# A change to a kernel

A Trainium2 kernel in raw Bass. Each change is traced through the code before it is run; then its result is given, and at the end why.

## The inputs

The reference program's inputs, by name, type and shape:

~~~text
L0_attn_x: float32 [2, 2048, 256]
L0_attn_ln_g: float32 [256]
L0_attn_ln_b: float32 [256]
L0_attn_W_in: float32 [256, 1024]
L0_attn_conv_w: float32 [512, 1, 4]
L0_attn_conv_b: float32 [512]
L0_attn_W_b: float32 [512, 16]
L0_attn_W_c: float32 [512, 16]
L0_attn_W_delta: float32 [512, 512]
L0_attn_b_delta: float32 [512]
L0_attn_log_A: float32 [512, 16]
L0_attn_Dp: float32 [512]
L0_attn_W_out: float32 [512, 256]
L0_ffn_rW1: float32 [256, 512]
L0_ffn_rb1: float32 [512]
L0_ffn_rW2: float32 [512, 4]
L0_ffn_rb2: float32 [4]
L0_ffn_We1: float32 [4, 256, 1024]
L0_ffn_be1: float32 [4, 1024]
L0_ffn_We2: float32 [4, 1024, 256]
L0_ffn_be2: float32 [4, 256]
L1_attn_Wq: float32 [256, 256]
L1_attn_bq: float32 [256]
L1_attn_Wk: float32 [256, 256]
L1_attn_bk: float32 [256]
L1_attn_Wv: float32 [256, 256]
L1_attn_bv: float32 [256]
L1_attn_Wo: float32 [256, 256]
L1_attn_bo: float32 [256]
L1_attn_Wqs: float32 [3, 16]
L1_attn_bqs: float32 [3]
L1_attn_Wks: float32 [3, 16]
L1_attn_bks: float32 [3]
L1_attn_Wvs: float32 [3, 16]
L1_attn_bvs: float32 [3]
L1_attn_temp: float32 []
L1_ffn_W1: float32 [256, 1024]
L1_ffn_b1: float32 [1024]
L1_ffn_W2: float32 [1024, 256]
L1_ffn_b2: float32 [256]
~~~

## The kernel

This version passes the check below. Parts that the changes do not touch are left out, as marked.

~~~python
from contextlib import ExitStack
import numpy as np
import concourse.bass as bass
from concourse import mybir
F32 = mybir.dt.float32
BF16 = mybir.dt.bfloat16
I32 = mybir.dt.int32
ALU = mybir.AluOpType
ACT = mybir.ActivationFunctionType
AX = mybir.AxisListType
P = 128
B, L, D = 2, 2048, 256
TOK = B * L
CH = 512
NCH = TOK // CH
CB = L // CH
TT = CH // P
# ... lines 18 to 22 left out
NE = 4
RB = 2 * D // P
HB = 4 * D // P
NH = 16
HD = D // NH
C3 = 3
# ... lines 29 to 34 stand in the diff
        engine.wait_ge(semaphore, value)
def wait_alone(engine, passed, semaphore, value):
    at_least(engine, semaphore, value)
    engine.sem_inc(passed, 1)
def layer_norm(nc, dve, steps, c, src, dst, tmp, passed):
    done = [0]
    def step(last, alone=False):
        last.then_inc(steps, 1)
        done[0] += 1
        if alone:
            wait_alone(dve, passed, steps, c * LN_STEPS + done[0])
        else:
            dve.wait_ge(steps, c * LN_STEPS + done[0])
    stats, mv, ve, half, seed, r, t = tmp
    n = src.shape[1]
    for i in range(n):
        last = nc.vector.bn_stats(stats[:, i, :], src[:, i, :])
    step(last, alone=True)
    for i in range(n):
        last = nc.vector.bn_aggr(mv[:, i, :], stats[:, i, :])
    step(last)
    step(nc.vector.tensor_scalar(ve, mv[:, :, 1], EPS, None, ALU.add))
    step(nc.vector.tensor_scalar(half, ve, -0.5, None, ALU.mult))
    step(nc.vector.tensor_scalar(seed, ve.bitcast(I32), 1, None, ALU.logical_shift_right))
    step(nc.vector.tensor_scalar(r.bitcast(I32), seed, -1.0, float(RSQRT_SEED), ALU.mult, ALU.add))
    for _ in range(3):
        step(nc.vector.tensor_tensor(t, r, r, ALU.mult))
        step(nc.vector.tensor_tensor(t, t, half, ALU.mult))
        step(nc.vector.scalar_tensor_tensor(r, t, 1.5, r, ALU.add, ALU.mult))
    for i in range(n):
        last = nc.vector.tensor_scalar(dst[:, i, :], src[:, i, :], mv[:, i, 0:1], r[:, i:i + 1],
# ... lines 66 to 71 stand in the diff
            sb(name + "_seed", [P, TT], I32)[:], sb(name + "_r", [P, TT])[:],
            sb(name + "_t", [P, TT])[:])
SLOT_OF_DOWN = [7, 8, 9, 10, 11, 12, 15, 16]
DOWN_BANK = [4, 5, 4, 5, 4, 4, 5, 4]
DOWN_AFTER = [None, None, 0, 1, 2, 4, 3, 5]
SLOT_OF_UP = [6, 7, 8, 9, 10, 11, 13, 14]
C_RING = 2
def mamba_moe_qkv(nc, a, scr, chunks=NCH):
    with ExitStack() as ctx:
        def sb(name, shape, dt=F32):
            return ctx.enter_context(nc.sbuf_tensor(name, shape, dt))
# ... lines 83 to 90 left out
        cols = sb("cols", [P, a["cols"].shape[1]])
        neg_a = sb("neg_a", [P, NS * DB])
        r_w1 = sb("r_w1", [P, KD, RB * P])
        r_w2 = sb("r_w2", [P, RB, NE])
        r_b2 = sb("r_b2", [P, NE])
        e_w1 = sb("e_w1", [P, 2, KD, HB * P])
        e_w2 = sb("e_w2", [P, 2, HB, D])
        e_b2 = sb("e_b2", [NE, D])
# ... lines 99 to 107 left out
        xn_tok = sb("xn_tok", [P, TT, D])
# ... lines 109 to 125 left out
        x1_tok = sb("x1_tok", [P, TT, D])
        x2_tok = sb("x2_tok", [P, TT, D])
        x1T = sb("x1T", [P, KD, CH])
        lg = sb("lg", [P, TT, NE])
        lmax = sb("lmax", [P, TT])
        lexp = sb("lexp", [P, TT, NE])
        prob = sb("prob", [P, TT, NE])
        beats = sb("beats", [P, NE, TT, NE])
        rank = sb("rank", [P, TT, NE])
        cw = sb("cw", [P, TT, NE])
        cwT = sb("cwT", [NE, TT, P])
        hid = sb("hid", [P, HB, CH])
        rh = hid[:, 0:RB, :]
        x2T = x1T
        vT = hid[:, 0:2, :]
        v_tok = hid[:, 6:8, :].rearrange("p a (s n) -> p (a s) n", n=D)
        q_f = sb("q_f", [P, KD, CH])
        k_f = sb("k_f", [P, KD, CH])
        bc_rest = q_f[0:6 * NS, 0, :]
        bc_mid = q_f[0:6 * NS, 1, :].bitcast(BF16)[:, 0:CH]
        cr = soft[0:CX, 0:2, :]
        kb_f = cr[0:NH, 1, :]
        xc = hid[0:CX, 4:6, :]
        parts = sb("parts", [P, 3, KD, CH], BF16)
        kb_parts = sb("kb_parts", [NH, 3, CH], BF16)
        ln_tmp = ln_buffers(sb, "ln")
        ps = ctx.enter_context(nc.psum_tensor("ps1", [P, 8, CH], F32))
        names = """w_mamba w_moe setup_dve x_loaded residual_loaded ln0_steps xn_turned xnT_ready xbr_mm xbr_copied
            tap_ready conv_steps halo_put xb_ready z_mm gate_ready delta_mm bc_mm bc_copied pre_ready abs_ready
            soft_ready delta_ready du_ready bc_steps b_mm c_stored decay_ready bx_ready h_ready state_kept
# ... lines 156 to 162 stand in the diff
        c_loaded = [sem(f"c_loaded{i}") for i in range(C_RING)]
        w1_loaded = [sem("w1_loaded0"), sem("w1_loaded1")]
        w2_loaded = [sem("w2_loaded0"), sem("w2_loaded1")]
        order = [("router", i) for i in range(RB)] + [("logits", 0)]
        order += [("up", 0, i) for i in range(HB)] + [("cwT", i) for i in range(2)]
        order += [("up", 1, i) for i in range(HB)] + [("base", i) for i in range(2)]
# ... lines 169 to 195 left out
        def inside(c):
            return not isinstance(c, int) or 0 <= c < chunks
# ... lines 198 to 205 left out
        W_MAMBA = 16 * len(mamba_loads)
        W_MOE = 16 * (len(moe_loads) + len(moe_rows))
        @block.sync
        def _(sp):
            def load_x(c):
                at_least(sp, s["xn_turned"], c)
# ... lines 212 to 218 stand in the diff
                at_least(sp, s["hc_ready"], c * NS + n - C_RING + 1)
                sp.dma_start(c_sb[:, n % C_RING, :], scr["c"][bass.ds(c * NS + n, 1), :].partition_broadcast(P))\
                    .then_inc(c_loaded[n % C_RING], 16)
            def store_c(c):
                sp.wait_ge(s["bc_copied"], c + 1)
                sp.dma_start(scr["c"][bass.ds(c * NS, NS), :], bc_f[NS:2 * NS, :]).then_inc(s["c_stored"], 16)
            def load_w1(c, e):
                if e >= 2:
                    wait_full(sp, c, ("up", e - 2, HB - 1))
                elif not isinstance(c, int) or c > 0:
                    wait_full(sp, c - 1, ("up", e + 2, HB - 1))
                sp.dma_start(e_w1[:, e % 2], a["e_w1"][:, e]).then_inc(w1_loaded[e % 2], 16)
            def load_w2(c, e):
                at_least(sp, s["down_mm"], c * 2 * NE + 2 * (e - 2) + 2)
# ... lines 233 to 239 stand in the diff
                tok = bass.ds(c * CH, CH)
                for pair in range(2):
                    wait_read(sp, c, ("v_tok", pair))
                    sp.sem_inc(s["passed_sp"], 1)
                sp.dma_start(scr["v"][tok, :].rearrange("(s p) n -> p s n", p=P), v_tok)\
                    .then_inc(s["v_stored"], 16)
            def store_parts(c, i, name):
                wait_alone(sp, s["passed_sp"], s["parts_steps"], c * 8 + 4 * i + 4)
                for m in range(KD):
                    rows = bass.ds((c // CB) * D + m * P, P)
                    sp.dma_start(scr[name][rows, bass.ds(c % CB, 1), :, :].rearrange("p o i t -> p (o i) t"),
                                 parts[:, :, m, :]).then_inc(s[name + "_stored"], 16)
            def store_kb(c):
                wait_alone(sp, s["passed_sp"], s["kb_steps"], c * 5 + 5)
                sp.dma_start(scr["kb"][bass.ds((c // CB) * NH, NH), bass.ds(c % CB, 1), :, :]
                             .rearrange("p o i t -> p (o i) t"), kb_parts[:]).then_inc(s["kb_stored"], 16)
            def iteration(i):
                f, m, q = i + 1, i - 1, i - 2
                for n in range(NS):
                    if inside(i) and n + 2 < NS:
                        load_c(i, n + 2)
                    if n == 1 and inside(m):
                        load_w2(m, 1)
                    if n == 2 and inside(m):
                        load_residual(m)
                    if n == 2 and inside(q):
                        store_x2(q)
                    if n == 4 and inside(q):
                        store_v(q)
                    if n == 7 and inside(i + 2):
                        load_x(i + 2)
                    if n == 8 and inside(q):
                        store_parts(q, 0, "q")
                    if n in (8, 10) and inside(m):
# ... lines 274 to 286 left out
                    if n == 15 and inside(f):
                        wait_alone(sp, s["passed_sp"], s["c_stored"], 16 * (f + 1))
# ... lines 289 to 299 left out
            for t, src in moe_rows:
                sp.dma_start(t, src.partition_broadcast(P)).then_inc(s["w_moe"], 16)
# ... lines 302 to 308 left out
        def _(pe):
            mm = nc.tensor.matmul
            def broadcast(c, n):
                if n == 0:
                    pe.wait_ge(s["bc_steps"], c * 5 + 5)
                at_least(pe, s["bx_ready"], 2 * (c * NS + n - 1))
# ... lines 315 to 321 stand in the diff
                        last = nc.tensor.transpose(ps[:, 4 + k, i * P:(i + 1) * P],
                                                   xn_tok[:, i, k * P:(k + 1) * P], ident[:])
                last.then_inc(s["xn_turned"], 1)
            def project_x(c, blocks):
                for e in blocks:
                    if e < 2:
# ... lines 328 to 361 left out
            def project_out(c):
                pe.wait_ge(s["g_ready"], c + 1)
                at_least(pe, s["abs_ready"], (c + 2) * DB if not isinstance(c, int) or c + 2 <= chunks
                         else chunks * DB)
                at_least(pe, s["down_read"], c * 2 * NE)
                for i in (2, 3, 0, 1):
                    o = ps[:, 4 + i // 2, (i % 2) * D:(i % 2 + 1) * D]
                    for m in range(DB):
                        last = mm(o, g[:, m, i * P:(i + 1) * P], w_out[:, m, :],
# ... lines 371 to 377 stand in the diff
                                                   x1_tok[:, i, k * P:(k + 1) * P], ident[:])
                last.then_inc(s["x1_turned"], 1)
            def router(c):
                pe.wait_ge(s["x1T_ready"], c + 1)
                for i in range(RB):
# ... lines 383 to 389 left out
                for i in range(TT):
                    for k in range(RB):
                        last = mm(bank(("logits", 0))[:, i * NE:(i + 1) * NE],
# ... lines 393 to 395 left out
            def turn_weights(c):
                pe.wait_ge(s["router_steps"], c * 8 + 8)
                for j in range(2):
                    wait_free(pe, c, ("cwT", j))
                    for i in range(2):
                        last = nc.tensor.transpose(bank(("cwT", j))[0:NE, i * P:(i + 1) * P],
# ... lines 402 to 420 left out
            def down(c, e, pair):
# ... lines 422 to 429 left out
                if DOWN_AFTER[at] is not None:
                    pe.wait_ge(s["down_read"], c * 2 * NE + DOWN_AFTER[at] + 1)
# ... lines 432 to 434 left out
                for i in range(2):
                    for k in range(HB):
                        last = mm(ps[:, DOWN_BANK[at], i * D:(i + 1) * D],
                                  hid[:, k, (2 * pair + i) * P:(2 * pair + i + 1) * P],
                                  e_w2[:, e % 2, k, :], start=k == 0, stop=k == HB - 1)
                last.then_inc(s["down_mm"], 1)
            def project(c, key, w, rhs, rows=P):
                wait_free(pe, c, key)
                for k in range(KD):
                    last = mm(bank(key)[0:rows], w[:, k, :], rhs[:, k, :],
# ... lines 445 to 451 stand in the diff
                        last = nc.tensor.transpose(bank(("x2T", k))[:, i * P:(i + 1) * P],
                                                   x2_tok[:, i, k * P:(k + 1) * P], ident[:])
                    full(last, ("x2T", k))
            def project_v(c):
                wait_read(pe, c, ("x2T", 0))
# ... lines 457 to 481 left out
            def add_keys(c, i):
# ... lines 483 to 489 left out
                at_least(pe, s["down_read"], (c + 1) * 2 * NE)
# ... lines 491 to 493 left out
            def key_bias(c, i):
                pe.wait_ge(s["kadd_read"], (c + 1) * KD)
                if inside(i - 1):
                    pe.wait_ge(s["down_read"], (i - 1) * 2 * NE + 1)
                pe.sem_inc(s["passed_pe"], 1)
                mm(ps[0:NH, 4, :], bqs[:], cr[:, 0, :], start=True, stop=True).then_inc(s["kb_mm"], 1)
            def iteration(i):
# ... lines 501 to 503 left out
                for n in range(NS):
                    if n == 0 and inside(q):
                        down(q, NE - 1, 1)
# ... lines 507 to 532 left out
                    if n == 12 and inside(f):
                        if inside(m):
                            pe.wait_ge(s["down_read"], m * 2 * NE + 4)
# ... lines 536 to 540 left out
                    if inside(m):
# ... lines 542 to 544 left out
                        for j in range(2 * NE):
# ... lines 546 to 553 left out
                    if n in (13, 14) and inside(f):
                        if n == 13 and inside(m):
                            pe.wait_ge(s["down_read"], m * 2 * NE + 6)
                        project_delta(f, 2 * (n - 13) + 1)
                    if n == 8 and inside(q):
                        key_bias(q, i)
                    if inside(i) and n + 2 < NS:
                        broadcast(i, n + 2)
                    if inside(f) and n + 2 >= NS:
                        broadcast(f, n + 2 - NS)
            pe.wait_ge(s["w_mamba"], W_MAMBA)
            pe.wait_ge(s["setup_dve"], 6)
            iterations(pe, iteration)
        @block.scalar
        def _(act):
            fn = nc.scalar.activation
            def decays(c, n):
                for m in range(DB):
                    if n == 0 and m == 0:
                        act.wait_ge(s["delta_ready"], (c + 1) * 2)
                    at_least(act, s["h_ready"], (c * NS + n - 2) * DB + m + 1)
                    fn(decay[:, n % 2, m, :], delta[:, m, :], ACT.Exp,
                       scale=neg_a[:, n * DB + m:n * DB + m + 1]).then_inc(s["decay_ready"], 1)
            def y_begin(c):
                at_least(act, s["g_ready"], c)
                act.wait_ge(s["xb_ready"], (c + 1) * DB)
                for m in range(DB):
                    fn(y[:, m, :], xb[:, m, :], ACT.Copy, scale=col("d_skip", m)).then_inc(s["y_begun"], 1)
# ... lines 582 to 586 left out
            def copy_xn(c):
                act.wait_ge(s["xn_turned"], c + 1)
                at_least(act, s["z_mm"], c * DB)
                for k in range(KD):
                    fn(xnT[:, k, :], ps[:, 4 + k, :], ACT.Identity, scale=col("ln_g", k), bias=col("ln_b", k))\
                        .then_inc(s["xnT_ready"], 1)
            def copy_x(c, blocks):
# ... lines 594 to 596 left out
                for e in blocks:
                    act.wait_ge(s["xbr_mm"], c * DB + e + 1)
                    fn(x_br[:, e, TAPS - 1:], ps[:, 4 + e % 2, :], ACT.Copy).then_inc(s["xbr_copied"], 1)
                    fn(xb[:, e, :], ps[:, 4 + e % 2, :], ACT.Identity, scale=col("conv_w", (TAPS - 1) * DB + e),
# ... lines 601 to 610 left out
            def copy_delta(c, m):
# ... lines 612 to 616 left out
                src = ps[:, 5 - m % 2, :]
                fn(pre[:, m, :], src, ACT.Identity, bias=col("b_delta", m)).then_inc(s["pre_ready"], 1)
                fn(soft[:, m, :], src, ACT.Abs, bias=col("b_delta", m)).then_inc(s["abs_ready"], 1)
            def softplus(c):
                act.wait_ge(s["abs_ready"], (c + 1) * DB)
                for i in range(2):
                    half = slice(2 * i, 2 * i + 2)
                    fn(soft[:, half], soft[:, half], ACT.Exp, scale=-1.0).then_inc(s["soft_ready"], 1)
# ... lines 625 to 631 left out
            def gelu(c, key, dst, bias):
                wait_full(act, c, key)
                read(fn(dst, bank(key), ACT.Gelu, bias=bias), key)
# ... lines 635 to 641 left out
            def ups(c, e, half):
# ... lines 643 to 646 left out
                for i in range(4 * half, 4 * half + 4):
                    gelu(c, ("up", e, i), hid[:, i, :], col("e_b1", e * HB + i))
            def copy_v(c):
                at_least(act, s["down_mm"], (c + 1) * 2 * NE)
# ... lines 651 to 656 left out
            def copy_qk(c):
# ... lines 658 to 662 left out
                for j, (name, dst) in enumerate((("q", q_f), ("k", k_f))):
                    at_least(act, s["parts_steps"], 8 * c - 4 + 4 * j)
                    for m in range(KD):
                        wait_full(act, c, (name, m))
                        read(fn(dst[:, m, :], bank((name, m)), ACT.Identity,
                                bias=col("b" + name, m)), (name, m))
            def copy_cross(c):
                act.wait_ge(s["delta_ready"], 2 * (c + 3) if not isinstance(c, int) else 2 * min(c + 3, chunks))
                for i in range(4):
                    wait_full(act, c, ("cross", i))
                    dst = cr[:, i // 2, :] if i % 2 == 0 else xc[:, i // 2, :]
                    read(fn(dst, bank(("cross", i))[0:CX], ACT.Identity, bias=xcols[:, i:i + 1]), ("cross", i))
            def scale_bias(c):
                act.wait_ge(s["kb_mm"], c + 1)
                act.wait_ge(s["cross_steps"], c * 3 + 3)
                fn(kb_f, ps[0:NH, 4, :], ACT.Copy, scale=temp[0:NH, :]).then_inc(s["kb_scaled"], 1)
            def iteration(i):
# ... lines 680 to 682 left out
                for n in range(NS):
# ... lines 684 to 719 left out
                    if inside(m):
                        for j in range(2 * NE):
                            if n == SLOT_OF_UP[j]:
                                ups(m, j // 2, j % 2)
                    if n in (13, 14) and inside(f):
                        copy_delta(f, 2 * (n - 13) + 1)
                    if n == 8 and inside(q):
                        scale_bias(q)
                    if n == 15 and inside(f):
                        softplus(f)
            act.wait_ge(s["w_mamba"], W_MAMBA)
            fn(neg_a[:], neg_a[:], ACT.Exp).then_inc(s["neg_ready"], 1)
            act.wait_ge(s["setup_dve"], 6)
            iterations(act, iteration)
# ... lines 734 to 743 stand in the diff
                dve.wait_ge(s["delta_ready"], 2 * c)
                v.tensor_scalar(x_br[:, :, 0:TAPS - 1], x_br[:, :, CH:], keep, None, ALU.mult)\
                    .then_inc(s["halo_put"], 1)
            def conv(c, pair):
                for tap in range(TAPS - 1):
                    for j in range(2):
# ... lines 750 to 757 left out
                        v.scalar_tensor_tensor(xb[:, e, :], x_br[:, e, tap:tap + CH], col("conv_w", tap * DB + e),
                                               xb[:, e, :], ALU.mult, ALU.add).then_inc(s["conv_steps"], 1)
            def split_bc(c):
# ... lines 761 to 766 left out
                v.tensor_tensor(bc_rest, bc_f[:], bc3[:], ALU.subtract).then_inc(steps, 1)
# ... lines 768 to 771 left out
                v.tensor_tensor(bc3[4 * NS:, :], bc_rest[4 * NS:, :], bc_mid[4 * NS:, :],
                                ALU.subtract).then_inc(steps, 1)
            def deltas(c):
                at_least(dve, s["decay_ready"], c * NS * DB)
                for i in range(2):
# ... lines 777 to 780 left out
                    v.scalar_tensor_tensor(delta[:, half], pre[:, half], 0.0, soft[:, half],
                                           ALU.max, ALU.add).then_inc(s["delta_ready"], 1)
                at_least(dve, s["bx_ready"], c * NS * 2)
                for i in range(2):
                    half = slice(2 * i, 2 * i + 2)
                    dve.wait_ge(s["delta_ready"], c * 2 + i + 1)
                    v.tensor_tensor(du[:, half], delta[:, half], xb[:, half], ALU.mult)\
                        .then_inc(s["du_ready"], 1)
            def b_times(c, n, half):
# ... lines 790 to 794 left out
                v.tensor_tensor(ps[:, 0:2, :], du[:, 2 * half:2 * half + 2],
                                ps[:, 2 + n % 2:3 + n % 2, :].to_broadcast([P, 2, CH]), ALU.mult)\
                    .then_inc(s["bx_ready"], 1)
            def scans(c, n, half):
                if half == 0:
                    at_least(dve, s["y_added"], c * NS + n - 1)
                for m in (2 * half, 2 * half + 1):
# ... lines 802 to 804 left out
                    v.tensor_tensor_scan(h[:, n % 2, m, :], decay[:, n % 2, m, :], ps[:, m % 2, :],
                                         state[:, n, m:m + 1], ALU.mult, ALU.add)\
                        .then_inc(s["h_ready"], 1)
            def keep_state(c, n):
                keep = cols[:, bass.ds(COL_AT["keep"] + c + 1, 1)]
                dve.wait_ge(s["h_ready"], (c * NS + n + 1) * DB)
                v.tensor_tensor(state[:, n, :], h[:, n % 2, :, CH - 1], keep.to_broadcast([P, DB]), ALU.mult)\
                    .then_inc(s["state_kept"], 1)
            def gated(c):
# ... lines 814 to 828 stand in the diff
                read(v.tensor_tensor(lg[:], bank(("logits", 0))[:, 0:TT * NE].rearrange("p (s e) -> p s e", e=NE),
                                     r_b2[:].unsqueeze(1).to_broadcast([P, TT, NE]), ALU.add), ("logits", 0))
                wait_read(dve, c, ("logits", 0))
                v.tensor_reduce(lmax[:], lg[:], AX.X, ALU.max).then_inc(steps, 1)
                dve.wait_ge(steps, c * 8 + 1)
                v.tensor_tensor(lg[:], lg[:], lmax[:].unsqueeze(2).to_broadcast([P, TT, NE]),
                                ALU.subtract).then_inc(steps, 1)
            def weigh(c):
                steps = s["router_steps"]
                dve.wait_ge(s["lexp_ready"], c + 1)
                v.tensor_reduce(lmax[:], lexp[:], AX.X, ALU.add).then_inc(steps, 1)
# ... lines 840 to 842 left out
                v.tensor_tensor(prob[:], lexp[:], lmax[:].unsqueeze(2).to_broadcast([P, TT, NE]),
                                ALU.mult).then_inc(steps, 1)
                dve.wait_ge(steps, c * 8 + 5)
                for j in range(NE):
                    for lo, hi, op in ((0, j, ALU.is_gt), (j + 1, NE, ALU.is_ge)):
                        if hi > lo:
                            last = v.tensor_tensor(beats[:, j, :, lo:hi],
# ... lines 850 to 853 left out
                v.tensor_reduce(rank[:], beats[:].rearrange("p j s e -> p s e j"), AX.X, ALU.add)\
                    .then_inc(steps, 1)
                dve.wait_ge(steps, c * 8 + 7)
                v.scalar_tensor_tensor(cw[:], rank[:], 2.0, prob[:], ALU.is_lt, ALU.mult)\
                    .then_inc(steps, 1)
            def turned_weights(c):
                for j in range(2):
                    wait_full(dve, c, ("cwT", j))
                    read(v.tensor_copy(cwT[:, 2 * j:2 * j + 2, :].rearrange("e s p -> e (s p)"),
                                       bank(("cwT", j))[0:NE, 0:2 * P]), ("cwT", j))
            def base(c):
                dve.wait_ge(s["down_read"], c * 2 * NE + 2)
                for j in range(2):
                    wait_full(dve, c, ("base", j))
                    rows = x1_tok[:, 2 * j:2 * j + 2, :].rearrange("p s n -> p (s n)")
                    read(v.tensor_tensor(rows, bank(("base", j)), rows, ALU.add), ("base", j))
            def down(c, e, pair):
                at = 2 * e + pair
                dve.wait_ge(s["down_mm"], c * 2 * NE + at + 1)
# ... lines 873 to 875 left out
                    wait_read(dve, c, ("base", pair))
                else:
                    dve.wait_ge(s["down_read"], c * 2 * NE + at - 1)
                for i in range(2):
                    t = 2 * pair + i
                    last = v.scalar_tensor_tensor(x1_tok[:, t, :], ps[:, DOWN_BANK[at], i * D:(i + 1) * D],
# ... lines 882 to 895 stand in the diff
                steps = s["cross_steps"]
                for i in range(2):
                    v.tensor_tensor(cr[:, i, :], cr[:, i, :], xc[:, i, :], ALU.mult).then_inc(steps, 1)
                dve.wait_ge(steps, c * 3 + 2)
                v.tensor_tensor(cr[:, 0, :], cr[:, 0, :], cr[:, 1, :], ALU.subtract).then_inc(steps, 1)
            def keys(c):
                for m in range(KD):
                    dve.wait_ge(s["kadd_mm"], c * KD + m + 1)
                    v.tensor_tensor(k_f[:, m, :], ps[:, 4 + m, :], k_f[:, m, :], ALU.add)\
                        .then_inc(s["kadd_read"], 1)
                for m in range(KD):
                    dve.wait_ge(s["kadd_read"], c * KD + m + 1)
                    v.tensor_scalar(k_f[:, m, :], k_f[:, m, :], temp[:, 0:1], None, ALU.mult)\
                        .then_inc(s["k_steps"], 1)
            def split_bias(c):
                dve.wait_ge(s["kb_scaled"], c + 1)
                at_least(dve, s["kb_stored"], 16 * c)
# ... lines 913 to 915 left out
                v.tensor_tensor(kb_f, kb_f, part[0], ALU.subtract).then_inc(steps, 1)
# ... lines 917 to 919 left out
                v.tensor_tensor(part[2], kb_f, part[1], ALU.subtract).then_inc(steps, 2)
            def iteration(i):
                f, m, q = i + 1, i - 1, i - 2
                if isinstance(i, int) and i == 1:
                    dve.wait_ge(s["w_moe"], W_MOE)
                for n in range(NS):
                    if inside(i):
                        b_times(i, n, 0)
# ... lines 928 to 933 stand in the diff
                        logits(m)
                    if n == 7 and inside(q):
                        keys(q)
                    if inside(m):
                        if n == 10:
# ... lines 939 to 943 left out
                            turned_weights(m)
                    if inside(i):
                        b_times(i, n, 1)
                        scans(i, n, 1)
                        keep_state(i, n)
# ... lines 949 to 957 stand in the diff
                        weigh(m)
                    if n in (7, 9) and inside(f):
                        conv(f, (n - 7) // 2)
# ... lines 961 to 967 stand in the diff
                        deltas(f)
            v.memset(x_br[:, :, 0:TAPS - 1], 0.0).then_inc(s["halo_put"], 1)
            v.memset(state[:], 0.0).then_inc(s["setup_dve"], 1)
            v.memset(beats[:], 0.0).then_inc(s["setup_dve"], 2)
            dve.wait_ge(s["w_mamba"], W_MAMBA)
            v.tensor_copy(sel[:], part_rows[:])\
                .then_inc(s["setup_dve"], 2)
# ... lines 975 to 981 stand in the diff
            def times_c(c, n):
                pool.wait_ge(c_loaded[n % C_RING], 16 * (c * (NS // C_RING) + n // C_RING + 1))
                pool.wait_ge(s["h_ready"], (c * NS + n + 1) * DB)
                pool.wait_ge(s["state_kept"], c * NS + n + 1)
                for m in range(DB):
                    last = nc.gpsimd.tensor_tensor(h[:, n % 2, m, :], h[:, n % 2, m, :],
                                                   c_sb[:, n % C_RING, :], ALU.mult)
                last.then_inc(s["hc_ready"], 1)
            def add_y(c, n):
# ... lines 991 to 995 left out
                for m in range(DB):
                    last = nc.gpsimd.tensor_tensor(y[:, m, :], y[:, m, :], h[:, n % 2, m, :], ALU.add)
                last.then_inc(s["y_added"], 1)
            def split(c, i, src, part):
                steps, at = s["parts_steps"], c * 8 + 4 * i
                if part == 0:
                    if i == 0:
                        wait_read(pool, c, ("q", 0))
                        wait_read(pool, c, ("q", 1))
                        wait_alone(pool, s["passed_pool"], s["k_stored"], 32 * c)
                    else:
                        pool.wait_ge(s["k_steps"], KD * c + KD)
                        wait_alone(pool, s["passed_pool"], s["q_stored"], 32 * c + 32)
                    nc.gpsimd.tensor_copy(parts[:, 0], src).then_inc(steps, 1)
                elif part == 1:
                    pool.wait_ge(steps, at + 1)
                    nc.gpsimd.tensor_tensor(src, src, parts[:, 0], ALU.subtract).then_inc(steps, 1)
                elif part == 2:
                    wait_alone(pool, s["passed_pool"], steps, at + 2)
                    nc.gpsimd.tensor_copy(parts[:, 1], src).then_inc(steps, 1)
# ... lines 1016 to 1032 stand in the diff
KT = L // P
STEP = QC
PER_HEAD = KT * STEP
PAIR = 2
S_BANKS = 3
S_BANK = [i % S_BANKS for i in range(PER_HEAD - 4)] + [0, 1, 0, 1]
# ... lines 1039 to 1071 left out
def attention_ffn(nc, a, scr, out, heads=HEADS, chunks=NCH):
    batches, quads = heads // NH, NH // ROT
    with ExitStack() as ctx:
        def sb(name, shape, dt=F32):
            return ctx.enter_context(nc.sbuf_tensor(name, shape, dt))
# ... lines 1077 to 1103 left out
        hid = sb("hid_f", [P, HB, CH])
        ysum = sb("ysum", [P, TT, D])
        y = sb("y", [P, 2, TT, D])
        ln_tmp = ln_buffers(sb, "lnf")
        ps = ctx.enter_context(nc.psum_tensor("ps2", [P, 8, CH], F32))
        names = """loads v_loaded weights setup max_mm max_read max_ready neg_steps neg_stored
            v_staged scores_mm probs_ready av_mm av_copied inv_ready
            bias_added o_staged o_turned oT_ready wo_mm r_ready ln3_steps x3_turned x3T_ready
            x3b_ready up_mm hid_ready down_mm sum_ready ln4_steps y_stored
            passed_sp passed_dve passed_pool""".split()
# ... lines 1114 to 1120 left out
        def _(sp):
            def load_stack(u, j, slots):
                if slots is not None:
                    wait_alone(sp, s["passed_sp"], s["scores_mm"], slots)
                head = u & (HEADS - 1)
                rows = bass.ds(head * HD, HD)
                for i in range(6):
                    for dst, name, part in ((qs, "q", Q_PARTS[i]), (ks, "k", K_PARTS[i])):
                        sp.dma_start(dst[i * HD:(i + 1) * HD, j, :].rearrange("p (j t) -> p j t", t=CH),
                                     scr[name][rows, :, part, :]).then_inc(stack_loaded[j], 16)
                sp.dma_start(ks[STACK:K_MAX, j, :].rearrange("p (j t) -> p j t", t=CH),
                             scr["kb"][bass.ds(head, 1), :, :, :].rearrange("o j p t -> p (o j) t"))\
                    .then_inc(stack_loaded[j], 16)
            def load_neg(u, j):
# ... lines 1135 to 1137 left out
                wait_alone(sp, s["passed_sp"], s["neg_stored"], 16 * (u + 1))
# ... lines 1139 to 1157 left out
            def load_x2(c, j):
                sp.dma_start(xr[:, j], scr["x2"][bass.ds(c * CH, CH), :].rearrange("(s p) n -> p s n", p=P))\
                    .then_inc(x2_loaded[j], 16)
            def store_y(c):
                sp.wait_ge(s["ln4_steps"], (c + 1) * LN_STEPS)
                sp.dma_start(out[bass.ds(c * CH, CH), :].rearrange("(s p) n -> p s n", p=P), ysum[:])\
# ... lines 1164 to 1166 left out
            with sp.Fori(0, chunks // 2) as r:
                for j in range(2):
                    c = 2 * r + j
                    wait_alone(sp, s["passed_sp"], s["bias_added"], c + 1)
# ... lines 1171 to 1180 left out
        def _(pe):
# ... lines 1182 to 1278 left out
            def turn_x3(c):
                pe.wait_ge(s["ln3_steps"], (c + 1) * LN_STEPS)
# ... lines 1281 to 1293 left out
            def down(c):
                pe.wait_ge(s["hid_ready"], (c + 1) * HB)
                at_least(pe, s["sum_ready"], c)
                for i in range(TT):
                    for k in range(HB):
                        last = mm(ps[:, 6 + i // 2, (i % 2) * D:(i % 2 + 1) * D],
                                  hid[:, k, i * P:(i + 1) * P], w2[:, k, :],
                                  start=k == 0, stop=k == HB - 1)
                last.then_inc(s["down_mm"], 1)
# ... lines 1303 to 1317 left out
        def _(act):
# ... lines 1319 to 1348 left out
            def hidden(c):
                at_least(act, s["down_mm"], c)
                for i in range(HB):
                    act.wait_ge(s["up_mm"], c * HB + i + 1)
                    fn(hid[:, i, :], ps[:, i % 4, :], ACT.Relu, bias=b1[:, i:i + 1])\
# ... lines 1354 to 1362 left out
        def _(dve):
# ... lines 1364 to 1376 left out
            def negate(use, side, u):
                dve.wait_ge(s["max_mm"], use + 1)
                at_least(dve, s["neg_steps"], 3 * u)
                v.tensor_scalar(neg[:], ps[0:KT, slot(side), 0:P], -1.0, None, ALU.mult)\
# ... lines 1381 to 1385 left out
                v.tensor_tensor(neg_parts[:, 1, :], neg[:], neg_parts[:, 0, :], ALU.subtract)\
                    .then_inc(s["neg_steps"], 2)
            def normalise(use, side, u, h0):
# ... lines 1389 to 1393 left out
                v.tensor_tensor(o_all[:, bass.ds(b * KT, KT), bass.ds(hd * HD, HD)]
                                .rearrange("p (g t) n -> p t g n", t=TT),
                                o[:, :, :, 0:HD],
                                inv[:].unsqueeze(3).to_broadcast([P, TT, QC, HD]), ALU.mult)\
# ... lines 1398 to 1437 left out
            def stage_o(c, chunk):
                at_least(dve, s["o_turned"], c)
                v.tensor_copy(o_tok[:], o_all[:, bass.ds(chunk * TT, TT), :]).then_inc(s["o_staged"], 1)
            def norm3(c):
# ... lines 1442 to 1445 left out
                v.tensor_tensor(x3[:], ps[:, 4:6, :].rearrange("p a (s n) -> p (a s) n", n=D),
                                x3b[:], ALU.add).then_inc(s["r_ready"], 1)
                dve.wait_ge(s["r_ready"], c + 1)
                layer_norm(nc, dve, s["ln3_steps"], c, x3[:], x3[:], ln_tmp,
                           s["passed_dve"])
            def norm4(c):
                dve.wait_ge(s["down_mm"], c + 1)
                dve.wait_ge(s["x3b_ready"], c + 1)
                at_least(dve, s["y_stored"], 16 * c)
                v.tensor_tensor(ysum[:], ps[:, 6:8, :].rearrange("p a (s n) -> p (a s) n", n=D),
                                y[:, bass.ds(c & 1, 1)].rearrange("p o s n -> p (o s) n"), ALU.add)\
                    .then_inc(s["sum_ready"], 1)
                dve.wait_ge(s["sum_ready"], c + 1)
                layer_norm(nc, dve, s["ln4_steps"], c, ysum[:],
                           ysum[:], ln_tmp, s["passed_dve"])
# ... lines 1461 to 1469 left out
        def _(pool):
            def stage(u, b, hd, j):
                free = (u - ROT + 1) * KT
                wait_alone(pool, s["passed_pool"], s["av_mm"], free)
                column = bass.ds(hd * HD, HD)
                nc.gpsimd.tensor_copy(vh[:, j, :, 0:HD],
                                      v_all[:, bass.ds(b * KT, KT), bass.ds(hd * HD, HD)])\
# ... lines 1477 to 1490 left out
            with pool.Fori(0, chunks // 2) as r:
                for j in range(2):
                    c = 2 * r + j
                    pool.wait_ge(x2_loaded[j], 16 * (r + 1))
                    nc.gpsimd.tensor_tensor(x3b[:], xr[:, j], bo[:].unsqueeze(1).to_broadcast([P, TT, D]),
                                            ALU.add).then_inc(s["bias_added"], 1)
                    pool.wait_ge(s["ln3_steps"], (c + 1) * LN_STEPS)
                    nc.gpsimd.tensor_tensor(y[:, j], x3[:], b2[:].unsqueeze(1).to_broadcast([P, TT, D]),
                                            ALU.add).then_inc(s["x3b_ready"], 1)
COL_ORDER = [("ln_g", KD), ("ln_b", KD), ("conv_w", TAPS * DB), ("conv_b", DB), ("b_delta", DB),
             ("d_skip", DB), ("r_b1", RB), ("e_b1", NE * HB), ("bq", KD), ("bk", KD), ("bv", KD),
# ... lines 1502 to 1507 left out
def lay_out(i):
    def blocks(w):
        return np.ascontiguousarray(w.reshape(-1, P, w.shape[1]).transpose(1, 0, 2))
# ... lines 1511 to 1530 left out
    a["r_b2"] = i["L0_ffn_rb2"].reshape(1, NE)
# ... lines 1532 to 1561 left out
def kernel(**inputs):
# ... lines 1563 to 1567 left out
    a = {n[3:]: nc.dram_tensor(n, w.shape, mybir.dt.from_np(w.dtype), kind="ExternalInput").ap()
         for n, w in arrays.items()}
    out = nc.dram_tensor("out_y", [TOK, D], F32, kind="ExternalOutput").ap()
    scr = {n: nc.dram_tensor("scratch_" + n, shape, dt).ap() for n, (shape, dt) in SCRATCH.items()}
# ... lines 1572 to 1575 left out
~~~

## The check

Each version is built for the chip and then run in the instruction-level simulator with its race detector on. The run must end, and the outputs must be finite and agree with the reference within bounds. A version can fail by a data race, a semaphore race, a deadlock, NaN or inf, wrong values, a read of memory that it has not written, or a refusal by the build. The simulator fills memory that was never written with NaN and refuses most reads of bytes that still belong to an earlier tile.

## Change 1, to the kernel above

~~~diff
--- before.py
+++ after.py
@@ -29,6 +29,7 @@
 CX = C3 * NH
 EPS = 1e-5
 LN_STEPS = 16
+NORM_STEPS = 3
 RSQRT_SEED = 0x5F3759DF
 def at_least(engine, semaphore, value):
     if not (isinstance(value, int) and value <= 0):
@@ -66,6 +67,22 @@
                                        ALU.subtract, ALU.mult)
     step(last)
     assert done[0] == LN_STEPS
+def norm_stats(nc, dve, steps, c, src, tmp, passed):
+    stats, mv = tmp[0], tmp[1]
+    n = src.shape[1]
+    for i in range(n):
+        last = nc.vector.bn_stats(stats[:, i, :], src[:, i, :])
+    last.then_inc(steps, 1)
+    wait_alone(dve, passed, steps, c * NORM_STEPS + 1)
+    for i in range(n):
+        last = nc.vector.bn_aggr(mv[:, i, :], stats[:, i, :])
+    last.then_inc(steps, 1)
+def norm_apply(nc, steps, src, dst, tmp):
+    mv, r = tmp[1], tmp[5]
+    for i in range(src.shape[1]):
+        last = nc.vector.tensor_scalar(dst[:, i, :], src[:, i, :], mv[:, i, 0:1], r[:, i:i + 1],
+                                       ALU.subtract, ALU.mult)
+    last.then_inc(steps, 1)
 def ln_buffers(sb, name):
     return (sb(name + "_stats", [P, TT, 6])[:], sb(name + "_mv", [P, TT, 2])[:],
             sb(name + "_ve", [P, TT])[:], sb(name + "_half", [P, TT])[:],
@@ -156,7 +173,7 @@
             hc_ready y_begun y_added g_ready out_mm r_ready ln1_steps x1_turned x1T_ready router_steps lexp_ready
             down_mm down_read ln2_steps k_steps cross_steps kadd_mm kadd_read kb_mm kb_scaled kb_steps
             parts_steps x2_stored v_stored
-            q_stored k_stored kb_stored neg_ready passed_sp passed_pe passed_dve passed_pool""".split()
+            q_stored k_stored kb_stored neg_ready ln_eps ln0_scaled ln1_scaled ln2_scaled passed_sp passed_pe passed_dve passed_pool""".split()
         s = {n: sem(n) for n in names}
         side_full = [sem("side_full0"), sem("side_full1")]
         side_free = [sem("side_free0"), sem("side_free1")]
@@ -212,7 +229,7 @@
                 sp.dma_start(xn_tok[:], a["x"][bass.ds(c * CH, CH), :].rearrange("(s p) n -> p s n", p=P))\
                     .then_inc(s["x_loaded"], 16)
             def load_residual(c):
-                at_least(sp, s["ln2_steps"], c * LN_STEPS)
+                at_least(sp, s["ln2_steps"], c * NORM_STEPS)
                 sp.dma_start(x1_tok[:], a["x"][bass.ds(c * CH, CH), :].rearrange("(s p) n -> p s n", p=P))\
                     .then_inc(s["residual_loaded"], 16)
             def load_c(c, n):
@@ -233,7 +250,7 @@
                 sp.dma_start(e_w2[:, e % 2], a["e_w2"][:, e]).then_inc(w2_loaded[e % 2], 16)
             def store_x2(c):
                 tok = bass.ds(c * CH, CH)
-                sp.wait_ge(s["ln2_steps"], (c + 1) * LN_STEPS)
+                sp.wait_ge(s["ln2_steps"], (c + 1) * NORM_STEPS)
                 sp.dma_start(scr["x2"][tok, :].rearrange("(s p) n -> p s n", p=P), x2_tok[:])\
                     .then_inc(s["x2_stored"], 16)
             def store_v(c):
@@ -315,7 +332,7 @@
                 mm(ps[:, 2 + n % 2, :], sel[:, n:n + 1].to_broadcast([6 * NS, P]), bc3[:], start=True, stop=True)\
                     .then_inc(s["b_mm"], 1)
             def turn_xn(c):
-                pe.wait_ge(s["ln0_steps"], (c + 1) * LN_STEPS)
+                pe.wait_ge(s["ln0_steps"], (c + 1) * NORM_STEPS)
                 at_least(pe, s["gate_ready"], c * DB)
                 for k in range(KD):
                     for i in range(TT):
@@ -371,7 +388,7 @@
                                   start=m == 0, stop=m == DB - 1)
                 last.then_inc(s["out_mm"], 1)
             def turn_x1(c):
-                pe.wait_ge(s["ln1_steps"], (c + 1) * LN_STEPS)
+                pe.wait_ge(s["ln1_steps"], (c + 1) * NORM_STEPS)
                 for k in range(KD):
                     for i in range(TT):
                         last = nc.tensor.transpose(ps[:, 4 + k, i * P:(i + 1) * P],
@@ -445,7 +462,7 @@
                               start=k == 0, stop=k == KD - 1)
                 full(last, key)
             def turn_x2(c):
-                pe.wait_ge(s["ln2_steps"], (c + 1) * LN_STEPS)
+                pe.wait_ge(s["ln2_steps"], (c + 1) * NORM_STEPS)
                 for k in range(KD):
                     wait_free(pe, c, ("x2T", k))
                     for i in range(TT):
@@ -734,10 +751,12 @@
         @block.vector
         def _(dve):
             v = nc.vector
-            def norm0(c):
+            def norm0_stats(c):
                 dve.wait_ge(s["x_loaded"], 16 * (c + 1))
-                layer_norm(nc, dve, s["ln0_steps"], c, xn_tok[:], xn_tok[:], ln_tmp,
-                           s["passed_dve"])
+                norm_stats(nc, dve, s["ln0_steps"], c, xn_tok[:], ln_tmp, s["passed_dve"])
+            def norm0_apply(c):
+                dve.wait_ge(s["ln0_scaled"], c + 1)
+                norm_apply(nc, s["ln0_steps"], xn_tok[:], xn_tok[:], ln_tmp)
             def halo(c):
                 keep = cols[:, bass.ds(COL_AT["keep"] + c, 1)]
                 dve.wait_ge(s["conv_steps"], c * (TAPS - 1) * DB)
@@ -814,15 +833,17 @@
                 dve.wait_ge(s["y_added"], (c + 1) * NS)
                 dve.wait_ge(s["gate_ready"], (c + 1) * DB)
                 v.tensor_tensor(g[:], y[:], gate[:], ALU.mult).then_inc(s["g_ready"], 1)
-            def norm1(c):
+            def norm1_stats(c):
                 dve.wait_ge(s["out_mm"], c + 1)
                 dve.wait_ge(s["residual_loaded"], 16 * (c + 1))
                 v.scalar_tensor_tensor(x1_tok[:], x1_tok[:], 2.0,
                                        ps[:, 4:6, :].rearrange("p a (s n) -> p (a s) n", n=D),
                                        ALU.mult, ALU.add).then_inc(s["r_ready"], 1)
                 dve.wait_ge(s["r_ready"], c + 1)
-                layer_norm(nc, dve, s["ln1_steps"], c, x1_tok[:], x1_tok[:], ln_tmp,
-                           s["passed_dve"])
+                norm_stats(nc, dve, s["ln1_steps"], c, x1_tok[:], ln_tmp, s["passed_dve"])
+            def norm1_apply(c):
+                dve.wait_ge(s["ln1_scaled"], c + 1)
+                norm_apply(nc, s["ln1_steps"], x1_tok[:], x1_tok[:], ln_tmp)
             def logits(c):
                 steps = s["router_steps"]
                 wait_full(dve, c, ("logits", 0))
@@ -882,14 +903,16 @@
                                                   cw[:, t, e:e + 1], x1_tok[:, t, :],
                                                   ALU.mult, ALU.add)
                 last.then_inc(s["down_read"], 1)
-            def norm2(c):
+            def norm2_stats(c):
                 dve.wait_ge(s["down_read"], (c + 1) * 2 * NE)
+                norm_stats(nc, dve, s["ln2_steps"], c, x1_tok[:], ln_tmp, s["passed_dve"])
+            def norm2_apply(c):
+                dve.wait_ge(s["ln2_scaled"], c + 1)
                 at_least(dve, s["x2_stored"], 16 * c)
                 if not isinstance(c, int) or c > 0:
                     for k in range(KD):
                         wait_full(dve, c - 1, ("x2T", k))
-                layer_norm(nc, dve, s["ln2_steps"], c, x1_tok[:], x2_tok[:], ln_tmp,
-                           s["passed_dve"])
+                norm_apply(nc, s["ln2_steps"], x1_tok[:], x2_tok[:], ln_tmp)
             def crossed(c):
                 for i in range(4):
                     wait_read(dve, c, ("cross", i))
@@ -928,6 +951,12 @@
                         scans(i, n, 0)
                     if n < 2 and inside(q):
                         down(q, NE - 1, n)
+                    if n == 1 and inside(q):
+                        norm2_stats(q)
+                    if n == 2 and inside(m):
+                        norm1_stats(m)
+                    if n == 12 and inside(i + 2):
+                        norm0_stats(i + 2)
                     if n == 5 and inside(q):
                         crossed(q)
                     if n == 6 and inside(m):
@@ -949,9 +978,9 @@
                     if n == 0 and inside(m):
                         gated(m)
                     if n == 1 and inside(q):
-                        norm2(q)
+                        norm2_apply(q)
                     if n == 2 and inside(m):
-                        norm1(m)
+                        norm1_apply(m)
                     if n == 3 and inside(f) and inside(i):
                         halo(f)
                     if n == 6 and inside(m):
@@ -961,7 +990,7 @@
                     if n == 9 and inside(q):
                         split_bias(q)
                     if n == 12 and inside(i + 2):
-                        norm0(i + 2)
+                        norm0_apply(i + 2)
                     if n == 13 and inside(f):
                         split_bc(f)
                     if n == 15 and inside(f):
@@ -975,7 +1004,8 @@
             dve.wait_ge(s["neg_ready"], 1)
             v.tensor_scalar(neg_a[:], neg_a[:], -1.0, None, ALU.mult).then_inc(s["setup_dve"], 1)
             dve.wait_ge(s["setup_dve"], 6)
-            norm0(0)
+            norm0_stats(0)
+            norm0_apply(0)
             iterations(dve, iteration)
         @block.gpsimd
         def _(pool):
@@ -1016,17 +1046,31 @@
                 else:
                     pool.wait_ge(steps, at + 3)
                     nc.gpsimd.tensor_tensor(parts[:, 2], src, parts[:, 1], ALU.subtract).then_inc(steps, 1)
+            def scale(name, c):
+                pool.wait_ge(s[name + "_steps"], c * NORM_STEPS + 2)
+                nc.gpsimd.tensor_scalar(ln_tmp[2], ln_tmp[1][:, :, 1], EPS, None, ALU.add).then_inc(s["ln_eps"], 1)
+                pool.wait_ge(s["ln_eps"], 1)
+                nc.gpsimd.tensor_tensor(ln_tmp[5], ln_tmp[2], ln_tmp[3], ALU.pow)\
+                    .then_inc(s[name + "_scaled"], 1)
             def iteration(i):
-                q = i - 2
+                m, q = i - 1, i - 2
                 for n in range(NS):
                     if inside(i):
                         times_c(i, n)
+                    if n == 0 and inside(q):
+                        scale("ln2", q)
+                    if n == 1 and inside(m):
+                        scale("ln1", m)
+                    if n == 11 and inside(i + 2):
+                        scale("ln0", i + 2)
+                    if inside(i):
                         add_y(i, n)
                     if 4 <= n < 8 and inside(q):
                         split(q, 0, q_f[:], n - 4)
                     if 9 <= n < 13 and inside(q):
                         split(q, 1, k_f[:], n - 9)
             pool.wait_ge(s["setup_dve"], 6)
+            scale("ln0", 0)
             iterations(pool, iteration)
 HEADS = B * NH
 QC = L // CH
~~~

### Trace

1. Hunks, in order.
 - `NORM_STEPS = 3` is added.
 - `norm_stats` and `norm_apply` are added. They use `tmp[0]` (stats), `tmp[1]` (mv) and `tmp[5]` (r).
 - Semaphores `ln_eps` and `ln0_scaled`, `ln1_scaled`, `ln2_scaled` are added.
 - On SP, `load_residual` and `store_x2` count `ln2_steps` in threes.
 - On PE, `turn_xn`, `turn_x1` and `turn_x2` count in threes.
 - On DVE, `norm0`, `norm1` and `norm2` split into stats and apply, placed around the scans at n=12, 2 and 1. The prologue for chunk 0 is split too.
 - On Pool, `scale` is added with calls at n=0, 1, 11 and in the prologue. It touches `ln_tmp[1]`, `[2]`, `[3]` and `[5]`.

2. Do the new step counts agree? `norm_stats` increments once after the last `bn_stats` and once after the last `bn_aggr`; `norm_apply` increments once. That is 3 per chunk.
 - Chunk 0 runs 1, 2, 3 and chunk 1 runs 4, 5, 6.
 - `wait_alone(dve, passed, steps, c * NORM_STEPS + 1)` waits for 1, then 4. `scale` waits for 2, then 5. `turn_xn` waits for 3, then 6.
 - `load_residual(m)` waits for `3*m`, which is the apply of chunk m-1.
 - The second kernel still uses `LN_STEPS` with its own `layer_norm` and `ln3`/`ln4` semaphores.

 The counts are consistent.

3. Do Pool and DVE wait on each other in a circle?
 - At Pool n=0, `times_c(i, 0)` is followed by `scale("ln2", q)`, which waits for `norm2_stats(q)` at DVE n=1, and only then by `add_y(i, 0)`. Before those stats DVE runs `scans(i, 1, 0)`, which needs `y_added >= i*NS + 0`. That count belongs to the previous chunk and is already met.
 - At Pool n=1, `scale("ln1", m)` waits for `norm1_stats(m)` at DVE n=2. The scan before it needs `y_added >= i*NS + 1`, which is `add_y(i, 0)`. Its only new condition is the ln2 statistics, issued at DVE n=1.
 - At Pool n=11, `scale("ln0", i+2)` waits for DVE n=12. The scan there needs `i*NS + 11`, which is `add_y(i, 10)`, already done.
 - The applies stand after `keep_state`, in the second half of n=1, 2 and 12, and need only the Pool scale before them.

 On the printed lines there is no cycle. The body of `iterations` is left out.

4. Are the shared `ln_tmp` buffers reused too early? The order on DVE is stats ln2 (n=1), apply ln2 (n=1), stats ln1 (n=2), apply ln1 (n=2), stats ln0 (n=12), apply ln0 (n=12). Pool's write of r for ln1 waits for `ln1_steps`, incremented by a `bn_aggr` that DVE issues after `norm2_apply`. The Trainium skill's PSUM page calls the VectorE queue strict FIFO, and its VectorE page describes a drain between instructions. The next `bn_aggr` writes mv only behind `wait_alone` on the increment of a `bn_stats` issued after the previous apply, and that apply itself waited for `scaled`, so Pool's read of mv precedes it. Nothing bad is found in this reuse.

5. The removed chain has to be matched to what replaces it. `layer_norm` wrote `ve`, `half`, `seed`, `r` and `t`, with `half` coming from `tensor_scalar(half, ve, -0.5, None, ALU.mult)`. The tuple order is `stats, mv, ve, half, seed, r, t`, so index 2 is `ve`, index 3 is `half` and index 5 is `r`. The new Pool code is:
 - `nc.gpsimd.tensor_scalar(ln_tmp[2], ln_tmp[1][:, :, 1], EPS, None, ALU.add)`
 - `nc.gpsimd.tensor_tensor(ln_tmp[5], ln_tmp[2], ln_tmp[3], ALU.pow)`

 The first writes variance plus epsilon. The second raises it to the power held in `ln_tmp[3]`, which must therefore be -0.5 everywhere.

6. Who writes `ln_tmp[3]` before the first `scale`?
 - `norm_stats` and `norm_apply` do not name index 3.
 - The DVE setup reads in full: memset of `x_br`, of `state`, of `beats`, the copy to `sel`, the negation of `neg_a`. Its `setup_dve` increments are 1+2+2+1 = 6, equal to the wait for 6, so no further setup increment is missing.
 - The Pool setup is only `pool.wait_ge(s["setup_dve"], 6)` and then `scale("ln0", 0)`. ACT's setup writes only `neg_a`.
 - The only printed writer of `half` was `layer_norm`, and the first kernel no longer calls it. The second kernel's buffers have the prefix `"lnf"` and are separate tensors.
 - Some SP load lines are left out, but the diff changes none of them, and the passing version computed this buffer on DVE.

 No printed line fills `ln_tmp[3]`.

7. The first trip by hand. `norm0_stats(0)` brings `ln0_steps` to 2. Pool adds epsilon and `ln_eps` becomes 1. `pool.wait_ge(s["ln_eps"], 1)` passes. Then `pow` reads the unwritten exponent. The simulator holds NaN there, and a positive variance raised to NaN is NaN, so all of `r` (128 by 4) is NaN. `norm0_apply(0)` would multiply every token of chunk 0 by it, and `xn_tok` would feed the transposes. This happens on every schedule, before the main loop.

8. Is the wait on `ln_eps` right later? It is the constant 1, while the semaphore rises by one at each `scale`. In the second call the count is already 1, so the wait no longer holds `pow` behind that call's `tensor_scalar`. The skill's GPSIMD page says each core serves its own 16 partitions and that consecutive Pool instructions are no barrier between cores. Here each partition is read by the core that wrote it, which weakens the hazard on silicon. The race detector may still see an unordered write and read of `ln_tmp[2]`. This can appear only from the second scale on.

9. Other legality. All operands of `scale` are in SBUF, so the ban on GpSimd in PSUM is not touched. The shapes are `[P, TT]` throughout. Whether Pool takes `pow` in this form, the Trainium skill does not say; a refusal there remains a residual possibility.

10. Weighing. The certain and earliest fault is the unwritten exponent in the very first `scale("ln0", 0)`; the constant `ln_eps` wait follows as a possible data race. An unwritten read could be labelled as such, but the simulator is described as filling such memory with NaN, so it should surface as NaN from the `pow`. The forecast is a failure by NaN on the way, with the unwritten-read class as its close neighbour.

Verdict before the run: it produces NaN or inf (chance of passing: 3 in 100).

### Result

The version read memory that it had not written, or went out of bounds.

~~~text
RuntimeError: Attempt to read data for sbuf tensor ln_half (id: 61) accessed memory that's uninitialized
~~~

## Trying a fix

Steps 6 and 7 found it: `ln_half` is `ln_tmp[3]`, the exponent of `pow`. The repair below fills it with -0.5 before `setup_dve` reaches 6. Step 8's stale `ln_eps` wait and a circle that step 3 missed, over `load_residual`, are mended too.

~~~diff
--- before.py
+++ after.py
@@ -174,5 +174,5 @@
             down_mm down_read ln2_steps k_steps cross_steps kadd_mm kadd_read kb_mm kb_scaled kb_steps
             parts_steps x2_stored v_stored
-            q_stored k_stored kb_stored neg_ready ln_eps ln0_scaled ln1_scaled ln2_scaled passed_sp passed_pe passed_dve passed_pool""".split()
+            q_stored k_stored kb_stored neg_ready ln0_scaled ln1_scaled ln2_scaled passed_sp passed_pe passed_dve passed_pool""".split()
         s = {n: sem(n) for n in names}
         side_full = [sem("side_full0"), sem("side_full1")]
@@ -756,5 +756,5 @@
                 norm_stats(nc, dve, s["ln0_steps"], c, xn_tok[:], ln_tmp, s["passed_dve"])
             def norm0_apply(c):
-                dve.wait_ge(s["ln0_scaled"], c + 1)
+                dve.wait_ge(s["ln0_scaled"], c * 2 + 2)
                 norm_apply(nc, s["ln0_steps"], xn_tok[:], xn_tok[:], ln_tmp)
             def halo(c):
@@ -843,5 +843,5 @@
                 norm_stats(nc, dve, s["ln1_steps"], c, x1_tok[:], ln_tmp, s["passed_dve"])
             def norm1_apply(c):
-                dve.wait_ge(s["ln1_scaled"], c + 1)
+                dve.wait_ge(s["ln1_scaled"], c * 2 + 2)
                 norm_apply(nc, s["ln1_steps"], x1_tok[:], x1_tok[:], ln_tmp)
             def logits(c):
@@ -908,5 +908,5 @@
                 norm_stats(nc, dve, s["ln2_steps"], c, x1_tok[:], ln_tmp, s["passed_dve"])
             def norm2_apply(c):
-                dve.wait_ge(s["ln2_scaled"], c + 1)
+                dve.wait_ge(s["ln2_scaled"], c * 2 + 2)
                 at_least(dve, s["x2_stored"], 16 * c)
                 if not isinstance(c, int) or c > 0:
@@ -954,6 +954,4 @@
                     if n == 1 and inside(q):
                         norm2_stats(q)
-                    if n == 2 and inside(m):
-                        norm1_stats(m)
                     if n == 12 and inside(i + 2):
                         norm0_stats(i + 2)
@@ -981,4 +979,5 @@
                         norm2_apply(q)
                     if n == 2 and inside(m):
+                        norm1_stats(m)
                         norm1_apply(m)
                     if n == 3 and inside(f) and inside(i):
@@ -998,5 +997,6 @@
             v.memset(x_br[:, :, 0:TAPS - 1], 0.0).then_inc(s["halo_put"], 1)
             v.memset(state[:], 0.0).then_inc(s["setup_dve"], 1)
-            v.memset(beats[:], 0.0).then_inc(s["setup_dve"], 2)
+            v.memset(beats[:], 0.0).then_inc(s["setup_dve"], 1)
+            v.memset(ln_tmp[3], -0.5).then_inc(s["setup_dve"], 1)
             dve.wait_ge(s["w_mamba"], W_MAMBA)
             v.tensor_copy(sel[:], part_rows[:])\
@@ -1049,6 +1049,7 @@
             def scale(name, c):
                 pool.wait_ge(s[name + "_steps"], c * NORM_STEPS + 2)
-                nc.gpsimd.tensor_scalar(ln_tmp[2], ln_tmp[1][:, :, 1], EPS, None, ALU.add).then_inc(s["ln_eps"], 1)
-                pool.wait_ge(s["ln_eps"], 1)
+                nc.gpsimd.tensor_scalar(ln_tmp[2], ln_tmp[1][:, :, 1], EPS, None, ALU.add)\
+                    .then_inc(s[name + "_scaled"], 1)
+                pool.wait_ge(s[name + "_scaled"], c * 2 + 1)
                 nc.gpsimd.tensor_tensor(ln_tmp[5], ln_tmp[2], ln_tmp[3], ALU.pow)\
                     .then_inc(s[name + "_scaled"], 1)
@@ -1060,5 +1061,5 @@
                     if n == 0 and inside(q):
                         scale("ln2", q)
-                    if n == 1 and inside(m):
+                    if n == 2 and inside(m):
                         scale("ln1", m)
                     if n == 11 and inside(i + 2):
~~~

The memset keeps `setup_dve` at 6 and precedes Pool's first `scale`. Each `_scaled` semaphore now counts two per chunk. At n=2, `load_c(i, 4)` needs `times_c(i, 2)` before SP reaches `load_residual(m)`; Pool's ln1 scale stood ahead of it, a circle. That scale now follows `times_c(i, 2)`, and the statistics follow `keep_state`. Left-out slots and the accuracy of `pow` remain risks, smaller than the prospect of passing. Chance of passing: 74 in 100.

The patched version passed the check.

The run confirms that the patched version passes the simulator's check; it was not run on a chip. The memset cures the unwritten read. The new `_scaled` counts and the moved ln1 work were never tested alone, so the circle and step 8's possible race rest on the printed lines. Given up is the early ln1 statistics: `norm1_stats(m)` now directly precedes its apply. Issuing `load_residual(m)` before `load_c(i, 4)` would also break the printed circle.

## Why change 1 failed

An SBUF operand that a Pool or DVE computation reads, like this exponent, needs a write that is ordered before its first read. The check's description and the message give the rule: the simulator refused the read outright, so `pow` gave no result. Before the change a DVE step of the same `layer_norm` call supplied the factor, and a wait followed it. A chip would be harmed too: by the code the exponent would be whatever bytes SBUF held there.

The trace in hindsight. The forecast was not right on the form: step 6 found the cause, but step 10's "it should surface as NaN from the `pow`" is false, because the read itself was refused. Step 7's NaN in `r` was never computed.

Step 3's "there is no cycle" is also false. At n=2 SP issues `load_c(i, 4)` before `load_residual(m)`; it waits for `hc_ready` of `i*NS + 3`, which is `times_c(i, 2)`. Pool stands before that, in `scale("ln1", m)`, awaiting statistics that need `residual_loaded`. No run reached it: the error came first. Step 3's claim that the applies "need only the Pool scale before them" is false as well: `norm2_apply` also waits for `x2_stored` and, after chunk 0, for the previous chunk's `x2T`. The patched version moves that scale to n=2, after `times_c(i, 2)`, and the statistics behind `keep_state`.

Step 8's constant wait is gone there: `c * 2 + 1`. Step 9's doubt is settled for the build and simulator: Pool `pow` passes.

To carry over. When a change replaces a computation but reuses its scratch buffers, find for every operand a write, kept or new, that is ordered before its first read. When a wait is put ahead of later work on the same engine, check that nothing that must satisfy it, a DMA queue's earlier entries included, waits for that work.
